# A change to a kernel

A Trainium2 kernel in raw Bass for eight cores. Each change is traced through the code before it is run; then its result is given, and at the end why.

## The inputs

From the reference program:

~~~python
kernel_name = 'mk_prb_d1_jaxref_1024_83de8c'
def setup_inputs(seed: int = 0):
    np.random.seed(seed)
    _w = jnp.asarray
    def _L0_attn_setup():
        import jax, jax.numpy as jnp
        import numpy as np
        DIM = 1024
        HEADS = 16
        HIDDEN = 2048
        EPS = 1e-06
        def _rmsnorm(x, scale):
            norm = jnp.linalg.norm(x, axis=-1, keepdims=True)
            return x * (scale * (x.shape[-1] ** 0.5 + EPS) / norm)
        key = jax.random.key(seed)
        ks = jax.random.split(key, 8)
        B, N, C = (4, 4096, DIM)
        s = 0.02
        return {'x': jax.random.normal(ks[0], (B, N, C), dtype=jnp.float32), 'scale1': jnp.ones((C,), jnp.float32), 'scale2': jnp.ones((C,), jnp.float32), 'gamma': jnp.ones((C,), jnp.float32), 'qkv_w': jax.random.normal(ks[1], (3 * C, C), jnp.float32) * s, 'proj_w': jax.random.normal(ks[2], (C, C), jnp.float32) * s, 'proj_b': jnp.zeros((C,), jnp.float32), 'conv1_w': jax.random.normal(ks[3], (HIDDEN, C), jnp.float32) * s, 'conv1_b': jnp.zeros((HIDDEN,), jnp.float32), 'conv2_w': jax.random.normal(ks[4], (C, HIDDEN), jnp.float32) * s, 'conv2_b': jnp.zeros((C,), jnp.float32)}
    _L0_attn_in = _L0_attn_setup()
    def _L0_ffn_setup():
        import jax, jax.numpy as jnp
        import numpy as np
        BLOCK = 16
        _GRID = jnp.array([0.0, 0.5, 1.0, 1.5, 2.0, 3.0, 4.0, 6.0], dtype=jnp.float32)
        _MID = jnp.array([0.25, 0.75, 1.25, 1.75, 2.5, 3.5, 5.0], dtype=jnp.float32)
        def fp4_quant_dequant(x):
            shape = x.shape
            xb = x.reshape(shape[:-1] + (shape[-1] // BLOCK, BLOCK))
            scale = jnp.max(jnp.abs(xb), axis=-1, keepdims=True) / 6.0
            scale = jnp.maximum(scale, jnp.float32(1e-12))
            xn = xb / scale
            idx = jnp.searchsorted(_MID, jnp.abs(xn))
            q = _GRID[idx] * jnp.sign(xn) * scale
            return q.reshape(shape)
        def fp4_linear(x, w):
            xq = fp4_quant_dequant(x)
            wq = fp4_quant_dequant(w)
            return jnp.einsum('bsk,nk->bsn', xq, wq)
        key = jax.random.key(seed)
        k1, k2, k3, k4 = jax.random.split(key, 4)
        H, I = (1024, 2816)
        x = jax.random.normal(k1, (4, 4096, H), dtype=jnp.float32)
        w_gate = jax.random.normal(k2, (I, H), dtype=jnp.float32) * 0.02
        w_up = jax.random.normal(k3, (I, H), dtype=jnp.float32) * 0.02
        w_down = jax.random.normal(k4, (H, I), dtype=jnp.float32) * 0.02
        return {'x': x, 'w_gate': w_gate, 'w_up': w_up, 'w_down': w_down}
    _L0_ffn_in = _L0_ffn_setup()
    _d = {
        "L0_attn_x": _L0_attn_in["x"],
        "L0_attn_scale1": _L0_attn_in["scale1"],
        "L0_attn_scale2": _L0_attn_in["scale2"],
        "L0_attn_gamma": _L0_attn_in["gamma"],
        "L0_attn_qkv_w": _L0_attn_in["qkv_w"],
        "L0_attn_proj_w": _L0_attn_in["proj_w"],
        "L0_attn_proj_b": _L0_attn_in["proj_b"],
        "L0_attn_conv1_w": _L0_attn_in["conv1_w"],
        "L0_attn_conv1_b": _L0_attn_in["conv1_b"],
        "L0_attn_conv2_w": _L0_attn_in["conv2_w"],
        "L0_attn_conv2_b": _L0_attn_in["conv2_b"],
        "L0_ffn_w_gate": _L0_ffn_in["w_gate"],
        "L0_ffn_w_up": _L0_ffn_in["w_up"],
        "L0_ffn_w_down": _L0_ffn_in["w_down"],
    }
    _x0 = _d["L0_attn_x"]
    _d["L0_attn_x"] = jax.random.normal(jax.random.fold_in(jax.random.key(seed), 1), (2, 8192, 1024), dtype=_x0.dtype)
    del _x0
    return _d
~~~

## The kernel

This version passes the check below. Parts that the changes do not touch are left out, as marked.

~~~python
import numpy as np
import ml_dtypes
from contextlib import ExitStack
import concourse.bass as bass
import concourse.mybir as mybir
from concourse.bass_utils import run_bass_kernel_spmd
F32 = mybir.dt.float32
BF16 = mybir.dt.bfloat16
AF = mybir.ActivationFunctionType
ALU = mybir.AluOpType
AX = mybir.AxisListType
BF = ml_dtypes.bfloat16
C = 1024
HID = 2048
IFF = 2816
NH = 16
# ... lines 17 to 22 left out
NSLOT = 4
SLOTB = 8704
OG0 = 12
class Waits:
    def __init__(self, engine):
        self.engine = engine
        self.seen = {}
    def wait_ge(self, sem, value):
        if self.seen.get(sem.num, 0) < value:
            self.engine.wait_ge(sem, value)
            self.seen[sem.num] = value
class Item:
    def __init__(self, kind, r, beat):
        self.kind = kind
        self.r = r
# ... lines 38 to 46 stand in the diff
    beats += [('qn', j) for j in range(8)]
    beats += [('proj', t) for t in range(T_own)]
    units = [('unit', (occ, u)) for occ in range(5) for u in range(T_own // 2)]
    units += [('unit', (5, u)) for u in range(T_own // 4)]
    convs = []
# ... lines 52 to 59 stand in the diff
        beats += convs[done:upto]
        done = upto
    beats += convs[done:]
    beats += [('drain', 0), ('drain', 1)]
    beats += [('down', t) for t in range(T_own)]
# ... lines 65 to 74 left out
    items = []
    cd = cp = 0.0
    for b, (kind, a) in enumerate(beats):
# ... lines 78 to 85 left out
        elif kind == 'fin':
            cd += 8.0
            cp += 12.0
        elif kind == 'qn':
            cd += 1.5
            cp += 2.0
        elif kind == 'proj':
# ... lines 93 to 106 stand in the diff
            k = jobs[0][0]
            if cd < dve.get(k, 0.0) or cp < pool[k]:
                break
            cd -= dve.get(k, 0.0)
            cp -= pool[k]
# ... lines 112 to 118 stand in the diff
def build_nc(S_batch, S_core):
    nc = bass.Bass('TRN2', target_bir_lowering=False)
    NGO = S_core // 512
    T_own = S_core // 128
    T_all = S_batch // 128
    NW = IFF // 128
    def din(name, shape, dt=F32):
        return nc.dram_tensor(name, shape, dt, kind='ExternalInput').ap()
    def dtmp(name, shape, dt):
        return nc.dram_tensor(name, shape, dt, kind='Internal').ap()
# ... lines 129 to 155 left out
    beats, items = make_plan(T_all, T_own)
    NB = len(beats)
# ... lines 158 to 171 stand in the diff
            loads[it.slot] += 1
            it.load = 16 * loads[it.slot]
        if it.quant:
            n_quant += 1
            it.q = n_quant
        if it.kind in 'gudxhp':
# ... lines 178 to 182 left out
        it.before = 16 * uses[it.slot]
        if it.kind != 'w':
            uses[it.slot] += 1
        it.store = 16 * uses[it.slot]
    item_of = {(it.kind, it.r): it for it in items}
    n_unit_pairs = 0
    pair0 = {}
    for kind, a in beats:
        if kind == 'unit':
            pair0[a] = n_unit_pairs
# ... lines 193 to 209 stand in the diff
    def sems(name, n):
        return [sem(f'{name}{i}') for i in range(n)]
    L_k = sems('l_wk', 8)
    L_v = sems('l_wv', 8)
    L_x = sems('l_x', 6)
    L_xn = sems('l_xn1_', 4)
# ... lines 216 to 223 stand in the diff
    L_xn2 = sems('l_xn2_', 2)
    L_rg = sems('l_rg', 2)
    L_xq = sem('l_xqT')
    L_cw = sems('l_cw', 6)
    L_x2T = sem('l_x2T')
    L_oat = sems('l_oat', 2)
    L_ob = sems('l_ob', 2)
    L_wd = sem('l_wd')
    L_hT = sems('l_hT', 2)
    L_yo = sems('l_yo', 4)
    L_y = sems('l_y', 4)
    A_fold0 = sem('a_fold0')
# ... lines 236 to 240 left out
    A_v = sem('a_v')
    A_qsq = sem('a_qsq')
# ... lines 243 to 245 left out
    A_c1 = sem('a_c1')
    A_xn = sem('a_xn')
    A_tr = sem('a_tr')
# ... lines 249 to 259 left out
    V_wk = sem('v_wk')
    V_wv = sem('v_wv')
    V_tr = sem('v_tr')
# ... lines 263 to 275 left out
    G_init = sem('g_init')
# ... lines 277 to 280 left out
    G_c2 = sem('g_c2')
    P_tr = sem('p_tr')
    P_k = sem('p_k')
    P_v = sem('p_v')
    P_q = sem('p_q')
    P_kv = sem('p_kv')
    P_den = sem('p_den')
    P_num = sem('p_num')
    P_pj = sem('p_pj')
# ... lines 290 to 294 left out
    B = [es.enter_context(nc.psum_tensor(f'ps{i}', [128, 512], F32)) for i in range(8)]
    def at(name, shape, dt, off):
        n = 4 if dt == F32 else 2
        for s in shape[1:]:
            n *= s
        assert SB_LO + off + n <= SB_HI, (name, SB_LO + off + n - SB_HI)
        return nc.alloc_sbuf_tensor_at(name, shape, dt, offset=SB_LO + off)
# ... lines 302 to 322 left out
    mv = lin('mv', [128, 2 * T_all], F32)
    lnb = [lin(f'lnb{i}', [128, 4], F32) for i in range(2)]
    rall = lin('rall', [128, T_all], F32)
    nall = lin('nall', [128, 16], F32)
    kvbd = lin('kvbd', [128, 1024], BF16)
    ksbd = lin('ksbd', [128, 1024], BF16)
# ... lines 329 to 339 stand in the diff
    for part, o in ((0, 64), (1, 80), (2, 96)):
        for kc in range(8):
            wq_[part, kc] = at(f'w{part}_{kc}', [128, C], BF16, A0 + (o + 2 * kc) * KB)
    stA = [at(f'stA{i}', [128, C], F32, A0 + i * 4 * KB) for i in range(8)]
    stB = [at(f'stB{i}', [128, C], F32, A0 + (48 + i * 4) * KB) for i in range(8)]
# ... lines 345 to 352 stand in the diff
               A0 + ((128 if g == 0 else 24 + 8 * g) + j) * KB) for j in range(8)]
           for g in range(NGO)]
    pj = [at(f'pj{kc}', [128, C], BF16, A0 + (80 + 2 * kc) * KB) for kc in range(8)]
    xo = [at(f'xo{i}', [128, C], F32, A0 + (96 + 4 * i) * KB) for i in range(4)]
    qsq = [at(f'qsq{i}', [128, 512], F32, A0 + (136 + 2 * i) * KB) for i in range(2)]
    zz = [at(f'zz{i}', [128, 512], F32, A0 + (140 + 2 * i) * KB) for i in range(2)]
    xn2 = [at(f'xn2_{i}', [128, C], BF16, A0 + (144 + 2 * i) * KB) for i in range(2)]
# ... lines 360 to 375 left out
    hqT = [[at(f'hqT{s}_{kc}', [128, 512], BF16,
               A0 + (hq0_at[kc] if s == 0 else 32 + kc) * KB) for kc in range(22)]
           for s in range(2)]
    yo = [at(f'yo{i}', [128, C], F32, SLOT0 + i * 4096) for i in range(4)]
    def blk(ap):
# ... lines 381 to 392 stand in the diff
    def n_rstd(p):
        return p + 1 + max(0, p + 1 - P_own)
# ... lines 395 to 398 left out
    NQ = 8 * NGO
    def sync_program(engine):
        sp = Waits(engine)
        def x_load(n):
            if n >= 6:
                sp.wait_ge(A_norm, n - 5)
                if n - 6 >= T_all - T_own:
                    sp.wait_ge(A_xn, n - 5 - (T_all - T_own))
            engine.dma_start(xb[n % 6][:], d_x[n * 128:(n + 1) * 128, :]
                             ).then_inc(L_x[n % 6], 16)
        def xT_load(n):
            sp.wait_ge(A_norm, n + 1)
            if n >= 16:
                sp.wait_ge(P_v, 2 * (n - 16) + 2)
            elif n >= 8:
                sp.wait_ge(V_wv, 8)
            else:
                sp.wait_ge(G_row, 2)
                sp.wait_ge(P_tr, 4)
            engine.dma_start(xT[(n // 4) % 4][:, :, (n % 4) * 128:(n % 4 + 1) * 128],
                             xn1[n % 4][:], transpose=True).then_inc(L_xn[n % 4], 16)
        def xo_load(t):
            if t >= 4:
                sp.wait_ge(L_oa[t % 4], 16 * (t // 4))
            else:
                sp.wait_ge(P_v, 2 * T_all)
# ... lines 425 to 427 left out
        def ring_load(occ, kcs):
            s, w = occ % 2, width(occ)
            for r in range(occ * 4, occ * 4 + w // 128):
                for k in 'gu':
                    it = item_of[k, r]
                    sp.wait_ge(L_st[it.slot], it.store)
            if occ == 0:
                sp.wait_ge(A_norm, T_all)
            elif occ == 1:
                sp.wait_ge(P_q, NQ)
            else:
                sp.wait_ge(P_up, pair0[occ - 1, 0])
            for kc in kcs:
                for m, dq in enumerate((d_wgq, d_wuq)):
                    engine.dma_start(ring[s][m][kc][:, 0:w],
                                     dq[occ * 512:occ * 512 + w, kc * 128:(kc + 1) * 128],
                                     transpose=True).then_inc(L_rg[s], 16)
# ... lines 445 to 450 stand in the diff
        def x2T_load(g):
            sp.wait_ge(L_xn2[0], 16 * (2 * g + 2))
            sp.wait_ge(L_xn2[1], 16 * (2 * g + 2))
            if g:
                sp.wait_ge(P_c1, 16 * g)
            else:
                sp.wait_ge(P_pj, 2 * 4)
# ... lines 458 to 461 left out
        def wd_load(n0, n1):
            for r in range(NW):
                it = item_of['d', r]
                sp.wait_ge(L_st[it.slot], it.store)
# ... lines 466 to 470 left out
        def hqT_load(g, k0, k1):
            for kc in range(k0, k1):
                occ = kc // 4
                us = [2 * g, 2 * g + 1] if occ < 5 else [g]
                for u in us:
                    sp.wait_ge(L_st[hitem[occ, u].slot], hitem[occ, u].store)
                if g >= 2:
                    sp.wait_ge(P_dn, 2 * (4 * (g - 2) + 4))
# ... lines 479 to 481 left out
        def cw_load(f):
            k = fold_st[f]
            if fold_before[f] is not None:
                e = fold_before[f]
                if e < 16:
                    sp.wait_ge(A_c1, e + 1)
                else:
                    sp.wait_ge(G_c2, e - 15)
            if k == 0:
                sp.wait_ge(A_q, NQ)
            elif k == 1:
                sp.wait_ge(V_oz, NQ)
            elif k == 2:
                sp.wait_ge(L_xn2[0], 16 * (T_own // 2))
                sp.wait_ge(L_xn2[1], 16 * (T_own // 2))
            else:
                sp.wait_ge(V_xn2, T_own)
                sp.wait_ge(G_xo, T_own)
# ... lines 500 to 503 left out
            engine.dma_start(cst[k][:], src).then_inc(L_cw[k], 16)
        engine.dma_start(ident[:], d_ident[:]).then_inc(L_id, 16)
# ... lines 506 to 515 stand in the diff
                    xT_load(n)
                    if n + 6 < T_all:
                        x_load(n + 6)
            elif kind == 'fin':
                for r in range(8):
                    it = item_of['p', r]
                    sp.wait_ge(L_st[it.slot], it.store)
                sp.wait_ge(P_k, 2 * T_all)
# ... lines 524 to 568 left out
    def scalar_program(engine):
        ac = Waits(engine)
        def fold0(kc):
            ac.wait_ge(L_k[kc], 16)
            ac.wait_ge(L_const[0], 16)
            engine.activation(wq_[1, kc][:], stA[kc][:], AF.Copy, scale=s1c[:, kc:kc + 1]
                              ).then_inc(A_fold0, 1)
        def rstd(p):
            var = mv[:, 4 * p:4 * p + 4].rearrange("p (i k) -> p i k", k=2)[:, :, 1]
            ln = lnb[p % 2]
            own = p >= P_own
            ac.wait_ge(V_ag, 2 * p + 2)
            ac.wait_ge(G_init, 2)
            engine.activation(ln[:, 0:2], var, AF.Ln).then_inc(A_ln, 1)
            if own:
                engine.activation(ln[:, 2:4], var, AF.Ln, bias=eps5[:]).then_inc(A_ln, 1)
            ac.wait_ge(A_ln, n_rstd(p))
            engine.activation(rall[:, 2 * p:2 * p + 2], ln[:, 0:2], AF.Exp, scale=-0.5
                              ).then_inc(A_rstd, 1)
            if own:
                c0 = 2 * (p - P_own)
                engine.activation(own_r[:, c0:c0 + 2], ln[:, 2:4], AF.Exp, scale=-0.5
                                  ).then_inc(A_rstd, 1)
        def norm(n):
# ... lines 593 to 598 left out
                ac.wait_ge(P_tr, n - 3)
            engine.activation(xn1[n % 4][:], xb[n % 6][:], AF.Identity, bias=nall[:, n % 16:n % 16 + 1],
# ... lines 601 to 607 stand in the diff
                ac.wait_ge(G_out, prev.pool)
            ac.wait_ge(V_own, r // 2 + 1)
            ac.wait_ge(A_rstd, n_rstd(n // 2))
            engine.activation(val[it.slot][:], xb[n % 6][:], AF.Identity,
                              bias=own_n[:, r:r + 1], scale=own_r[:, r:r + 1]
                              ).then_inc(A_xn, 1)
        def turned(n):
            ac.wait_ge(P_tr, n + 1)
            engine.copy(xT[0][:, 0:4, n * 128:(n + 1) * 128],
# ... lines 617 to 630 stand in the diff
                              cst[fold_st[f]][:], AF.Copy, scale=s2c[:, f // 2:f // 2 + 1]
                              ).then_inc(A_c1, 1)
        def k_square(t, hh):
# ... lines 634 to 655 stand in the diff
            if n >= 2:
                ac.wait_ge(A_q, n - 1)
            else:
                ac.wait_ge(L_xn[n], 16 * (T_all // 4 - 1))
            engine.activation(qsq[n % 2][:], B[q_bank(n)][:], AF.Square).then_inc(A_qsq, 1)
            ac.wait_ge(A_qsq, n + 1)
            if n == 0:
                ac.wait_ge(A_norm, T_all)
            engine.activation(phb[g][j][:], qsq[n % 2][:], AF.Exp, scale=-0.5
                              ).then_inc(A_q, 1)
        def item_g(it):
            sl = it.slot
            if it.quant:
                ac.wait_ge(V_u, it.q)
                if it.before:
                    ac.wait_ge(L_st[sl], it.before)
                engine.activation(mag[sl][:], val[sl][:], AF.Abs, scale=P22
                                  ).then_inc(A_abs, 1)
            elif it.kind == 'w':
                ac.wait_ge(L_job[sl], it.load)
                ac.wait_ge(V_wv, 8)
                engine.activation(wq_[0, it.r][:], val[sl][:], AF.Copy,
                                  scale=s1c[:, it.r:it.r + 1]).then_inc(A_fold, 1)
        def recip_den(g, j):
# ... lines 680 to 684 left out
            else:
                ac.wait_ge(L_xn[2 + n], 16 * (T_all // 4 - 1))
# ... lines 687 to 689 left out
            engine.activation(z[:], z[:], AF.Exp, scale=-1.0).then_inc(A_z, 1)
        def row_rms(t):
# ... lines 692 to 694 left out
            else:
                ac.wait_ge(A_kphi, T_all)
# ... lines 697 to 707 left out
                             ).then_inc(L_xn2[t % 2], 16)
        def y_load(t):
# ... lines 710 to 716 stand in the diff
                             ).then_inc(L_yo[t % 4], 16)
        for kc in range(8):
            engine.dma_start(stA[kc][:], d_qkvT[kc * 128:(kc + 1) * 128, C:2 * C]
                             ).then_inc(L_k[kc], 16)
        rstd(0)
# ... lines 722 to 727 left out
        rstd(1)
        for n in range(2, 4):
            norm(n)
        for b, (kind, a) in enumerate(beats):
            if kind == 'kv':
                t = a
# ... lines 734 to 751 stand in the diff
            elif kind == 'fin':
                for j in range(8):
# ... lines 754 to 769 left out
            elif kind == 'unit':
# ... lines 771 to 777 left out
                it = hitem[a]
# ... lines 779 to 786 stand in the diff
                            ac.wait_ge(G_out, prev.pool)
                    engine.activation(val[it.slot][:, k * w:(k + 1) * w],
                                      B[2 * (p % 3)][:, 0:w], AF.Silu).then_inc(A_silu, 1)
            elif kind == 'conv1':
                g, q = a
                for m in range(4 * q, 4 * q + 4):
# ... lines 793 to 796 left out
                    else:
                        ac.wait_ge(V_oz, NQ)
# ... lines 799 to 805 stand in the diff
            elif kind == 'drain' and a == 1:
# ... lines 807 to 820 left out
    def vector_program(engine):
        ve = Waits(engine)
        def stats(p):
            bn = bnb[p % 2]
            for i in range(2):
                n = 2 * p + i
                ve.wait_ge(L_x[n % 6], 16 * (n // 6 + 1))
# ... lines 828 to 830 left out
            ve.wait_ge(V_bn, 4 * p + 4)
# ... lines 832 to 870 left out
        def round_blocks(it):
            sl = it.slot
            ve.wait_ge(A_abs, it.q)
            engine.scalar_tensor_tensor(val[sl][:], mag[sl][:], M22, val[sl][:],
                                        ALU.max, ALU.add).then_inc(V_t, 1)
            ve.wait_ge(V_t, it.q)
# ... lines 877 to 879 left out
        def normalise_num(g, j):
            n = g * 8 + j
            ve.wait_ge(P_num, n + 1)
            ve.wait_ge(A_z, n + 1)
            engine.tensor_tensor(phb[g][j][:], B[2 * (n % 2)][:], zz[n % 2][:], ALU.mult
                                 ).then_inc(V_oz, 1)
        def add_x1(t):
            for hh in range(2):
                cs = slice(hh * 512, (hh + 1) * 512)
                ve.wait_ge(P_pj, 2 * t + hh + 1)
                ve.wait_ge(G_n, t + 1)
                engine.tensor_tensor(x1[t % 3][:, cs], B[4 + hh][:], x1[t % 3][:, cs], ALU.add
                                     ).then_inc(V_x1, 1)
        def scale_xn2(t):
            ve.wait_ge(A_r2, t + 1)
# ... lines 895 to 902 stand in the diff
                    if old:
                        round_blocks(old.pop(0))
            for it in old:
# ... lines 906 to 910 left out
        for kc in (0, 2, 4, 6):
            ve.wait_ge(L_k[kc], 16)
            ve.wait_ge(L_const[0], 16)
            engine.tensor_scalar(wq_[1, kc][:], stA[kc][:], s1c[:, kc:kc + 1], None, ALU.mult
                                 ).then_inc(V_wk, 1)
        stats(1)
        shift(1)
        for kc in range(8):
            ve.wait_ge(L_v[kc], 16)
# ... lines 920 to 924 left out
        for b, (kind, a) in enumerate(beats):
# ... lines 926 to 955 left out
            elif kind == 'unit':
# ... lines 957 to 960 left out
                for k in range(C // w):
                    p = pair0[a] + k
                    hv = val[it.slot][:, k * w:(k + 1) * w]
                    ve.wait_ge(A_silu, p + 1)
                    ve.wait_ge(P_up, p + 1)
                    engine.tensor_tensor(hv, hv, B[2 * (p % 3) + 1][:, 0:w], ALU.mult
                                         ).then_inc(V_h, 1)
            elif kind == 'conv2':
                for hh in range(2):
                    cs = slice(hh * 512, (hh + 1) * 512)
                    ve.wait_ge(P_c2, 2 * a + hh + 1)
                    ve.wait_ge(L_oat[a % 2], 16 * (a // 2 + 1))
                    engine.tensor_tensor(oat[a % 2][:, cs], B[6 + hh][:], oat[a % 2][:, cs],
                                         ALU.add).then_inc(V_oa, 1)
            elif kind == 'down':
                for hh in range(2):
                    cs = slice(hh * 512, (hh + 1) * 512)
                    ve.wait_ge(P_dn, 2 * a + hh + 1)
                    ve.wait_ge(L_yo[a % 4], 16 * (a // 4 + 1))
                    engine.tensor_tensor(yo[a % 4][:, cs], B[2 * (a % 4) + hh][:],
# ... lines 981 to 987 stand in the diff
        def src_of(it):
# ... lines 989 to 1008 left out
        def load(it):
            engine.dma_start(val[it.slot][:], src_of(it)).then_inc(L_job[it.slot], 16)
        def finish_item(it):
            sl = it.slot
            if it.quant:
                gp.wait_ge(V_r, it.q)
                engine.tensor_tensor(blk(out[sl][:]), blk(val[sl][:]),
                                     scl[sl][:].unsqueeze(2).broadcast_to([128, 64, QB]),
                                     ALU.mult).then_inc(G_out, 1)
                gp.wait_ge(G_out, it.pool)
            elif it.kind == 'p':
                gp.wait_ge(L_job[sl], it.load)
                gp.wait_ge(L_const[4], 16)
                if it.before:
                    gp.wait_ge(L_st[sl], it.before)
                engine.tensor_tensor(out[sl][:], val[sl][:], gam[:], ALU.mult
                                     ).then_inc(G_out, 1)
                gp.wait_ge(G_out, it.pool)
            else:
                gp.wait_ge(A_fold, it.fold)
            if it.kind == 'h':
                engine.dma_start(dst_of(it), out[sl][:].rearrange(
# ... lines 1031 to 1038 stand in the diff
            if t >= 3:
                gp.wait_ge(V_xn2, t - 2)
                gp.wait_ge(G_xo, t - 2)
            else:
                gp.wait_ge(A_kphi, T_all)
                gp.wait_ge(P_kv, T_all)
            engine.tensor_scalar(x1[t % 3][:], xo[t % 4][:], own_r[:, t:t + 1],
                                 own_n[:, t:t + 1], ALU.mult, ALU.add).then_inc(G_n, 1)
        def x_sum(t):
            gp.wait_ge(V_x1, 2 * t + 2)
            gp.wait_ge(G_n, t + 1)
            engine.tensor_tensor(xo[t % 4][:], x1[t % 3][:], xo[t % 4][:], ALU.add
                                 ).then_inc(G_xo, 1)
            gp.wait_ge(G_xo, t + 1)
            engine.dma_start(d_oa[t * 128:(t + 1) * 128, :], xo[t % 4][:]
                             ).then_inc(L_oa[t % 4], 16)
        def c2_fold(f):
            gp.wait_ge(P_pj, 2 * T_own)
            for k in range(4):
                gp.wait_ge(L_oa[k], 16 * (T_own // 4))
            gp.wait_ge(L_cw[fold_st[f]], 16 * fold_use[f])
            engine.tensor_tensor(c2[f - 16][:], cst[fold_st[f]][:], gam[:], ALU.mult
                                 ).then_inc(G_c2, 1)
        def oat_load(t):
            gp.wait_ge(L_oa[t % 4], 16 * (t // 4 + 1))
            if t >= 2:
                gp.wait_ge(L_ob[t % 2], 16 * (t // 2))
            else:
                gp.wait_ge(G_xo, T_own)
                gp.wait_ge(V_xn2, T_own)
                gp.wait_ge(A_c1, 16)
                gp.wait_ge(G_c2, 16)
            engine.dma_start(oat[t % 2][:], d_oa[t * 128:(t + 1) * 128, :]
                             ).then_inc(L_oat[t % 2], 16)
        def oat_store(t):
            gp.wait_ge(V_oa, 2 * t + 2)
            engine.dma_start(d_oa[t * 128:(t + 1) * 128, :], oat[t % 2][:]
                             ).then_inc(L_ob[t % 2], 16)
        engine.dma_start(s1c[:], d_s1c[:]).then_inc(L_const[0], 16)
        engine.memset(eps6[:], 1e-6).then_inc(G_init, 1)
# ... lines 1079 to 1085 stand in the diff
            engine.dma_start(stB[kc][:], d_qkvT[kc * 128:(kc + 1) * 128, 2 * C:3 * C]
                             ).then_inc(L_v[kc], 16)
# ... lines 1088 to 1094 stand in the diff
            if n:
                gp.wait_ge(G_row, n)
            engine.dma_start(rowt[:], d_b[:]).then_inc(L_row, 16)
            gp.wait_ge(L_row, 16 * (n + 1))
            gp.wait_ge(L_const[4], 16)
            engine.tensor_tensor(dst[:], rowt[:], gam[0:1, :], ALU.mult).then_inc(G_row, 1)
        for b, (kind, a) in enumerate(beats):
# ... lines 1102 to 1117 left out
            elif kind == 'drain' and a == 0:
                oat_store(T_own - 1)
# ... lines 1120 to 1128 stand in the diff
            xt, i = xT[(t // 4) % 4], t % 4
            for kc in range(8):
                mm = engine.matmul(bank[:], xt[:, kc, i * 128:(i + 1) * 128],
                                   wq_[part, kc][:, hh * 512:(hh + 1) * 512],
                                   start=kc == 0, stop=kc == 7)
            mm.then_inc(done, 1)
        def turn(n):
            pe.wait_ge(L_id, 16)
            pe.wait_ge(A_norm, n + 1)
            if n >= 2:
                pe.wait_ge(A_tr, n - 1)
                pe.wait_ge(V_tr, n - 1)
# ... lines 1141 to 1146 left out
        def query(g, j):
            n = g * 8 + j
            if n == 0:
                pe.wait_ge(A_fold, 8)
# ... lines 1151 to 1157 stand in the diff
                pe.wait_ge(A_qsq, n - 3)
            else:
                pe.wait_ge(A_qsq, n - 1)
            for kc in range(8):
                mm = engine.matmul(B[q_bank(n)][:], wq_[0, kc][:, j * 128:(j + 1) * 128],
                                   xT[g][:, kc, :], start=kc == 0, stop=kc == 7)
            mm.then_inc(P_q, 1)
# ... lines 1165 to 1171 stand in the diff
                                   kp[:, j * 128:(j + 1) * 128], ve[:, j * 130:(j + 1) * 130],
                                   start=t == 0 and sl == 0,
                                   stop=t == T_all - 1 and j in (2, 5, 7))
            mm.then_inc(P_kv, 1)
        def num_den(g, j):
# ... lines 1177 to 1179 left out
            if n >= 2:
                pe.wait_ge(A_den, n - 1)
# ... lines 1182 to 1188 stand in the diff
                          start=True, stop=True).then_inc(P_num, 1)
        def proj_half(t, hh):
# ... lines 1191 to 1202 left out
            engine.matmul(B[4 + hh][:], ones1[:], gpb[:, hh * 512:(hh + 1) * 512],
                          start=False, stop=True).then_inc(P_pj, 1)
        turn(0)
        turn(1)
        for b, (kind, a) in enumerate(beats):
            if kind == 'kv':
                t = a
                if t < 4:
                    pe.wait_ge(A_tr, t + 1)
# ... lines 1212 to 1239 stand in the diff
                num_den(0, a)
            elif kind == 'proj':
# ... lines 1242 to 1249 left out
            elif kind == 'unit':
# ... lines 1251 to 1255 left out
                for k in range(nt):
# ... lines 1257 to 1262 left out
                    elif p < 2:
                        pe.wait_ge(A_den, NQ)
                        pe.wait_ge(V_oz, NQ)
# ... lines 1266 to 1329 left out
def _get_nc(S_batch, S_core):
    key = (S_batch, S_core)
    if key not in _NC_CACHE:
        _NC_CACHE[key] = build_nc(S_batch, S_core)
    return _NC_CACHE[key]
def kernel(L0_attn_x, L0_attn_scale1, L0_attn_scale2, L0_attn_gamma,
# ... lines 1336 to 1339 left out
    B, S, _ = x.shape
# ... lines 1341 to 1361 left out
    for c in range(n_cores):
# ... lines 1363 to 1365 left out
        rest = np.concatenate([x[b, :q * S_core], x[b, (q + 1) * S_core:]])
# ... lines 1367 to 1376 left out
~~~

## The check

Each version is built for the chip and then run in the instruction-level simulator with its race detector on. The run must end, and the outputs must be finite and agree with the reference within bounds. A version can fail by a data race, a semaphore race, a deadlock, NaN or inf, wrong values, a read of memory that it has not written, or a refusal by the build. The simulator fills memory that was never written with NaN and refuses most reads of bytes that still belong to an earlier tile.

## Change 1, to the kernel above

~~~diff
--- before.py
+++ after.py
@@ -38,9 +38,11 @@
         self.beat = beat
 def stat_beat(p):
     return p - 2 if p < 6 else 2 * p - 8
+def rstd_beat(p):
+    return stat_beat(p) + (0 if p < 6 else 1)
 def norm_beat(n):
     p = n // 2
-    return stat_beat(p) + 1 + (n % 2 if p >= 6 else 0)
+    return rstd_beat(p) + 1 + (n % 2 if p >= 6 else 0)
 def make_plan(T_all, T_own):
     beats = [('kv', t) for t in range(T_all)]
     beats += [('fin', 0)]
@@ -52,8 +54,8 @@
     for g in range(T_own // 4):
         convs += [('conv1', (g, q)) for q in range(4)]
         convs += [('conv2', 4 * g + i) for i in range(4)]
-    beats += units[:12]
-    rest, tail, done = units[12:], 8, 0
+    beats += units[:7]
+    rest, tail, done = units[7:], 8, 0
     for k, u in enumerate(rest):
         beats.append(u)
         upto = (k + 1) * (len(convs) - tail) // len(rest)
@@ -93,14 +95,14 @@
             cd += 3.8 if a < T_own // 2 else 0.5
             cp += 2.4 if a < T_own // 2 else 0.0
         elif kind == 'unit':
-            cd -= 0.4
+            cd -= 1.0
             cp += 4.2
             items.append(Item('h', a, b))
         elif kind == 'conv1':
-            cd += 6.9
+            cd += 6.0
             cp += 6.9
         elif kind == 'conv2':
-            cd += 5.4
+            cd += 4.6
             cp += 5.0
         room = 3
         while jobs and room and kind != 'unit':
@@ -112,7 +114,7 @@
             items.append(Item(k, jobs[0][1], b))
             jobs.pop(0)
             room -= 1
-        cd = min(cd, 10.0)
+        cd = min(cd, 8.0)
         cp = min(cp, 10.0)
     assert not jobs, jobs
     return beats, items
@@ -158,14 +160,24 @@
     first_beat = {}
     for b, (kind, a) in enumerate(beats):
         first_beat.setdefault(kind, b)
-    by_beat = [[] for _ in range(NB + 1)]
+    last_kv = first_beat['fin'] - 1
+    by_beat = [[] for _ in range(NB + 2)]
+    by_round = [[] for _ in range(NB + 3)]
     n_quant = n_pool = n_fold = 0
-    uses = [0] * NSLOT
-    loads = [0] * NSLOT
+    uses = [0] * (NSLOT + 2)
+    loads = [0] * (NSLOT + 2)
+    user = [None] * (NSLOT + 2)
     for n, it in enumerate(items):
         it.n = n
-        it.slot = n % NSLOT
+        free = NSLOT + 2 if it.beat <= last_kv - 2 else NSLOT
+        it.slot = min(range(free), key=lambda k: (user[k].n if user[k] else -1, k))
+        it.prev, it.next = user[it.slot], None
+        if it.prev:
+            it.prev.next = it
+        user[it.slot] = it
         by_beat[it.beat].append(it)
+        it.round_beat = it.beat + (2 if it.beat < last_kv else 1)
+        by_round[it.round_beat].append(it)
         it.quant = it.kind in 'gudxh'
         it.load = 0
         if it.kind not in 'hx':
@@ -193,17 +205,23 @@
             n_unit_pairs += 2 if a[0] < 5 else 4
     unit_order = [a for kind, a in beats if kind == 'unit']
     hitem = {a: item_of['h', a] for a in unit_order}
-    fold_st = [f % 2 if f < 8 else f % 6 for f in range(32)]
+    fold_st = [f % 6 if f < 18 else 4 + f % 2 for f in range(32)]
     fold_before = [max([e for e in range(f) if fold_st[e] == fold_st[f]], default=None)
                    for f in range(32)]
     fold_use = [sum(fold_st[e] == fold_st[f] for e in range(f + 1)) for f in range(32)]
+    fold_last = [max(f for f in range(32) if fold_st[f] == k) for k in range(6)]
     fold_loads, fold_ops = {}, {}
-    f = 0
-    for b, (kind, a) in enumerate(beats):
-        if f < 32 and (kind == 'unit' or kind == 'proj' and a >= T_own - 4):
-            fold_loads[b] = [f, f + 1]
-            fold_ops[b + 1] = [f, f + 1]
-            f += 2
+    f, b = 0, first_beat['unit']
+    for k in [2, 4] + [3] * 4 + [2] * 7:
+        if f == 0:
+            fold_loads[b - 3] = [0, 1]
+            fold_ops[b] = [0, 1]
+        else:
+            fold_loads[b] = list(range(f, f + k))
+            fold_ops[b + 1] = list(range(f, f + k))
+            b += 1
+        f += k
+    assert f == 32, f
     es = ExitStack()
     def sem(name):
         return es.enter_context(nc.semaphore(name=name))
@@ -216,8 +234,8 @@
     L_const = sems('l_const', 5)
     L_id = sem('l_ident')
     L_row = sem('l_row')
-    L_job = sems('l_job', NSLOT)
-    L_st = sems('l_st', NSLOT)
+    L_job = sems('l_job', NSLOT + 2)
+    L_st = sems('l_st', NSLOT + 2)
     L_pj = sem('l_pj')
     L_xo = sems('l_xo', 4)
     L_oa = sems('l_oa', 4)
@@ -329,11 +347,12 @@
     SLOT0 = cur[0]
     A0 = SLOT0 + NSLOT * SLOTB
     KB = 1024
-    val = [at(f'val{i}', [128, C], F32, SLOT0 + i * SLOTB) for i in range(NSLOT)]
-    mag = [at(f'mag{i}', [128, C], F32, SLOT0 + i * SLOTB + 4096) for i in range(NSLOT)]
-    out = [at(f'out{i}', [128, C], BF16, SLOT0 + i * SLOTB + 4096) for i in range(NSLOT)]
-    scl = [at(f'scl{i}', [128, 64], F32, SLOT0 + i * SLOTB + 8192) for i in range(NSLOT)]
-    inv = [at(f'inv{i}', [128, 64], F32, SLOT0 + i * SLOTB + 8448) for i in range(NSLOT)]
+    slot_at = [SLOT0 + i * SLOTB for i in range(NSLOT)] + [A0, A0 + SLOTB]
+    val = [at(f'val{i}', [128, C], F32, o) for i, o in enumerate(slot_at)]
+    mag = [at(f'mag{i}', [128, C], F32, o + 4096) for i, o in enumerate(slot_at)]
+    out = [at(f'out{i}', [128, C], BF16, o + 4096) for i, o in enumerate(slot_at)]
+    scl = [at(f'scl{i}', [128, 64], F32, o + 8192) for i, o in enumerate(slot_at)]
+    inv = [at(f'inv{i}', [128, 64], F32, o + 8448) for i, o in enumerate(slot_at)]
     xqT = [at(f'xqT{kc}', [128, S_core], BF16, A0 + kc * 4 * KB) for kc in range(8)]
     xT = [at(f'xT{s}', [128, 8, 512], BF16, A0 + (32 + 8 * s) * KB) for s in range(4)]
     wq_ = {}
@@ -345,8 +364,10 @@
     xb = [at(f'xb{i}', [128, C], F32, A0 + (112 + 4 * i) * KB) for i in range(6)]
     xn1 = [at(f'xn1_{i}', [128, C], BF16, A0 + (136 + 2 * i) * KB) for i in range(4)]
     ksq = [at(f'ksq{i}', [128, C], F32, A0 + (144 + 4 * i) * KB) for i in range(2)]
-    kphi = [at(f'kphi{i}', [128, C], BF16, A0 + (152 + 2 * i) * KB) for i in range(2)]
-    vext = [at(f'vext{i}', [128, NH * 65], BF16, A0 + 156 * KB + 2080 * i) for i in range(2)]
+    kphi = [at(f'kphi{i}', [128, C], BF16, A0 + (152 + 2 * i if i < 2 else 18) * KB)
+            for i in range(3)]
+    vext = [at(f'vext{i}', [128, NH * 65], BF16,
+               A0 + (156 * KB + 2080 * i if i < 2 else 20 * KB)) for i in range(3)]
     rowt = at('rowt', [1, C], F32, A0 + 40 * KB)
     ident = at('ident', [128, 128], BF16, A0 + 44 * KB)
     phb = [[at(f'phb{g}_{j}', [128, 512], BF16,
@@ -381,12 +402,17 @@
         return ap.rearrange("p (a b) -> p a b", b=QB)
     def width(occ):
         return 512 if occ < 5 else 256
+    def kv_bank(t, k):
+        return (0, 1, 2, 3, 7)[(4 * t + k) % 5]
     def q_bank(n):
-        return n % 4 if n < 8 else 6 + n % 2
+        return (2, 3, 1, 0)[n % 4] if n < 8 else 6 + n % 2
     P_own = OG0 * 2
     stats_of = {}
     for p in range(2, T_all // 2):
         stats_of.setdefault(stat_beat(p), []).append(p)
+    rstds_of = {}
+    for p in range(2, T_all // 2):
+        rstds_of.setdefault(rstd_beat(p), []).append(p)
     norms_of = {}
     for n in range(4, T_all):
         norms_of.setdefault(norm_beat(n), []).append(n)
@@ -445,6 +471,9 @@
         def xqT_load(kc):
             for t in range(T_own):
                 it = item_of['x', t]
+                sp.wait_ge(L_st[it.slot], it.store)
+            sp.wait_ge(P_kv, T_all)
+            for it in user[NSLOT:]:
                 sp.wait_ge(L_st[it.slot], it.store)
             engine.dma_start(xqT[kc][:], d_xq[:, kc * 128:(kc + 1) * 128],
                              transpose=True).then_inc(L_xq, 16)
@@ -506,10 +535,11 @@
         x_load(0)
         x_load(1)
         sp.wait_ge(L_k[3], 16)
-        for n in range(2, 6):
+        x_load(2)
+        x_load(3)
+        sp.wait_ge(L_v[5], 16)
+        for n in range(4, 10):
             x_load(n)
-        for n in range(4):
-            x_load(n + 6)
         for b, (kind, a) in enumerate(beats):
             if kind == 'kv':
                 for n in norms_of.get(b, []):
@@ -601,7 +631,7 @@
                               scale=rall[:, n:n + 1]).then_inc(A_norm, 1)
         def own_norm(r):
             n, it = T_all - T_own + r, item_of['x', r]
-            prev = items[it.n - NSLOT]
+            prev = it.prev
             if prev.kind == 'w':
                 ac.wait_ge(A_fold, prev.fold)
             else:
@@ -617,14 +647,7 @@
                         B[4 + 2 * (n % 2)][:].rearrange("p (k c) -> p k c", c=128)
                         ).then_inc(A_tr, 1)
         def c1_fold(f):
-            if f < 2:
-                ac.wait_ge(P_pj, 2 * 8)
-            elif f == 4:
-                ac.wait_ge(P_pj, 2 * 12)
-            elif f == 8:
-                ac.wait_ge(P_pj, 2 * T_own)
-            elif f == 12:
-                ac.wait_ge(P_q, NQ)
+            ac.wait_ge(P_pj, 2 * T_own)
             ac.wait_ge(L_cw[fold_st[f]], 16 * fold_use[f])
             ac.wait_ge(L_const[1], 16)
             engine.activation(c1[f // 2][:, (f % 2) * C:(f % 2 + 1) * C],
@@ -634,22 +657,22 @@
             ac.wait_ge(P_k, 2 * t + hh + 1)
             if t >= 2:
                 ac.wait_ge(A_kphi, t - 1)
-            engine.activation(ksq[t % 2][:, hh * 512:(hh + 1) * 512], B[hh][:], AF.Square
+            engine.activation(ksq[t % 2][:, hh * 512:(hh + 1) * 512], B[kv_bank(t, hh)][:], AF.Square
                               ).then_inc(A_ksq, 1)
         def k_phi(t):
             ac.wait_ge(A_ksq, 2 * t + 2)
-            if t >= 2:
-                ac.wait_ge(P_kv, t - 1)
-            engine.activation(kphi[t % 2][:], ksq[t % 2][:], AF.Exp, scale=-0.5
+            if t >= 3:
+                ac.wait_ge(P_kv, t - 2)
+            engine.activation(kphi[t % 3][:], ksq[t % 2][:], AF.Exp, scale=-0.5
                               ).then_inc(A_kphi, 1)
         def v_copy(t, hh):
             ac.wait_ge(P_v, 2 * t + hh + 1)
-            ac.wait_ge(G_init, 6)
-            if t >= 2:
-                ac.wait_ge(P_kv, t - 1)
-            engine.copy(vext[t % 2][:].rearrange("p (h e) -> p h e", e=65)
+            ac.wait_ge(G_init, 6 if t < 2 else 7)
+            if t >= 3:
+                ac.wait_ge(P_kv, t - 2)
+            engine.copy(vext[t % 3][:].rearrange("p (h e) -> p h e", e=65)
                         [:, hh * 8:hh * 8 + 8, 0:64],
-                        B[2 + hh][:].rearrange("p (h e) -> p h e", e=64)).then_inc(A_v, 1)
+                        B[kv_bank(t, 2 + hh)][:].rearrange("p (h e) -> p h e", e=64)).then_inc(A_v, 1)
         def q_phi(g, j):
             n = g * 8 + j
             ac.wait_ge(P_q, n + 1)
@@ -710,7 +733,7 @@
             if t >= 4:
                 ac.wait_ge(L_y[t % 4], 16 * (t // 4))
             else:
-                for it in items[-NSLOT:]:
+                for it in user[:NSLOT]:
                     ac.wait_ge(L_st[it.slot], it.store)
             ac.wait_ge(L_ob[t % 2], 16 * (t // 2 + 1))
             engine.dma_start(yo[t % 4][:], d_oa[t * 128:(t + 1) * 128, :]
@@ -734,18 +757,18 @@
                 k_square(t, 0)
                 k_square(t, 1)
                 k_phi(t)
-                for p in stats_of.get(b, []):
-                    rstd(p)
                 if t == 0:
                     turned(2)
                     turned(3)
                 ns = norms_of.get(b, [])
+                v_copy(t, 0)
                 for n in ns[:1]:
                     norm(n)
-                v_copy(t, 0)
                 v_copy(t, 1)
                 for n in ns[1:]:
                     norm(n)
+                for p in rstds_of.get(b, []):
+                    rstd(p)
                 for n in ns:
                     if n >= T_all - T_own:
                         own_norm(n - (T_all - T_own))
@@ -779,8 +802,8 @@
                 for k in range(C // w):
                     p = pair0[a] + k
                     ac.wait_ge(P_gate, p + 1)
-                    if k == 0 and it.n >= NSLOT:
-                        prev = items[it.n - NSLOT]
+                    if k == 0:
+                        prev = it.prev
                         if prev.kind == 'w':
                             ac.wait_ge(A_fold, prev.fold)
                         else:
@@ -799,7 +822,11 @@
                         ac.wait_ge(L_xn2[0], 16 * (T_own // 2))
                         ac.wait_ge(L_xn2[1], 16 * (T_own // 2))
                         ac.wait_ge(G_xo, T_own)
-                        ac.wait_ge(G_c2, 16)
+                        e = fold_last[m // 4]
+                        if e < 16:
+                            ac.wait_ge(A_c1, e + 1)
+                        else:
+                            ac.wait_ge(G_c2, e - 15)
                     ac.wait_ge(L_const[2], 16)
                     engine.activation(hdT[m][:], B[6 + m % 2][:], AF.Gelu,
                                       bias=c1bc[:, m:m + 1]).then_inc(A_gelu, 1)
@@ -895,8 +922,7 @@
             engine.tensor_scalar(xn2[t % 2][:], x1[t % 3][:], ssq[:, t:t + 1], None, ALU.mult
                                  ).then_inc(V_xn2, 1)
         def jobs(b):
-            old = list(by_beat[b - 1]) if b else []
-            old = [it for it in old if it.quant]
+            old = [it for it in by_round[b] if it.quant]
             for it in by_beat[b]:
                 if it.quant:
                     scale_blocks(it)
@@ -981,7 +1007,7 @@
                                          yo[a % 4][:, cs], ALU.add).then_inc(V_y, 1)
             jobs(b)
             if kind == 'kv':
-                for p in stats_of.get(b, []):
+                for p in rstds_of.get(b, []):
                     shift(p)
     def gpsimd_program(engine):
         gp = Waits(engine)
@@ -1031,8 +1057,8 @@
                     "p (i c) -> p i c", c=width(it.r[0]))).then_inc(L_st[sl], 16)
             elif it.kind != 'w':
                 engine.dma_start(dst_of(it), out[sl][:]).then_inc(L_st[sl], 16)
-            if it.n + NSLOT < len(items) and items[it.n + NSLOT].kind not in 'hx':
-                load(items[it.n + NSLOT])
+            if it.next and it.next.kind not in 'hx':
+                load(it.next)
         def x_norm(t):
             gp.wait_ge(L_xo[t % 4], 16 * (t // 4 + 1))
             gp.wait_ge(V_own, T_own // 2)
@@ -1079,7 +1105,7 @@
         engine.memset(eps5[:], 1e-5).then_inc(G_init, 1)
         engine.memset(kvbd[:], 0.0).then_inc(G_init, 1)
         engine.memset(ksbd[:], 0.0).then_inc(G_init, 1)
-        for v in vext:
+        for v in vext[:2]:
             engine.memset(v[:], 1.0).then_inc(G_init, 1)
         gp.wait_ge(L_k[5], 16)
         for kc in range(8):
@@ -1088,7 +1114,11 @@
         engine.dma_start(s2c[:], d_s2c[:]).then_inc(L_const[1], 16)
         engine.dma_start(c1bc[:], d_c1bc[:]).then_inc(L_const[2], 16)
         engine.dma_start(ones1[:], d_ones1[:]).then_inc(L_const[3], 16)
-        for it in items[:NSLOT]:
+        gp.wait_ge(L_v[5], 16)
+        gp.wait_ge(V_wk, 4)
+        gp.wait_ge(A_fold0, 4)
+        engine.memset(vext[2][:], 1.0).then_inc(G_init, 1)
+        for it in items[:NSLOT + 2]:
             load(it)
         engine.dma_start(gam[:], d_gamma.partition_broadcast(128)).then_inc(L_const[4], 16)
         for n, (d_b, dst) in enumerate(((d_pb, gpb), (d_c2b, gc2b))):
@@ -1120,9 +1150,8 @@
             for f in fold_ops.get(b, []):
                 if f >= 16:
                     c2_fold(f)
-            if b:
-                for it in by_beat[b - 1]:
-                    finish_item(it)
+            for it in by_round[b]:
+                finish_item(it)
     def tensor_program(engine):
         pe = Waits(engine)
         def project(bank, t, part, hh, done):
@@ -1151,7 +1180,7 @@
             if n < 2:
                 pe.wait_ge(A_ksq, 2 * T_all - 1 + n)
             elif n < 4:
-                pe.wait_ge(A_v, 2 * T_all - 3 + n)
+                pe.wait_ge(A_v, 2 * T_all - 6 + 2 * n)
             elif n in (8, 9):
                 pe.wait_ge(V_kv, 12)
             elif n < 8:
@@ -1165,7 +1194,7 @@
         def kv(t):
             pe.wait_ge(A_kphi, t + 1)
             pe.wait_ge(A_v, 2 * t + 2)
-            kp, ve = kphi[t % 2], vext[t % 2]
+            kp, ve = kphi[t % 3], vext[t % 3]
             for j in range(8):
                 bank, sl = B[4 + j // 3], j % 3
                 mm = engine.matmul(bank[:, sl * 130:(sl + 1) * 130],
@@ -1182,7 +1211,7 @@
                 pe.wait_ge(V_oz, n - 1)
             else:
                 pe.wait_ge(V_kv, 12)
-                pe.wait_ge(A_qsq, 6 + 2 * n)
+                pe.wait_ge(A_qsq, 8)
             engine.matmul(B[pb + 1][:], ksbd[:, j * 128:(j + 1) * 128], phb[g][j][:],
                           start=True, stop=True).then_inc(P_den, 1)
             engine.matmul(B[pb][:], kvbd[:, j * 128:(j + 1) * 128], phb[g][j][:],
@@ -1212,28 +1241,36 @@
                     pe.wait_ge(V_tr, t + 1)
                 else:
                     pe.wait_ge(L_xn[t % 4], 16 * (t // 4))
+                if t == 0:
+                    pe.wait_ge(V_wk, 4)
+                    pe.wait_ge(A_fold0, 4)
+                if t >= 2:
+                    pe.wait_ge(A_v, 2 * (t - 2) + 2)
+                project(B[kv_bank(t, 0)], t, 1, 0, P_k)
                 if t:
                     pe.wait_ge(A_ksq, 2 * (t - 1) + 1)
-                else:
-                    pe.wait_ge(V_wk, 4)
-                    pe.wait_ge(A_fold0, 4)
-                project(B[0], t, 1, 0, P_k)
+                project(B[kv_bank(t, 1)], t, 1, 1, P_k)
+                if t >= 2:
+                    kv(t - 2)
                 if t:
                     pe.wait_ge(A_ksq, 2 * (t - 1) + 2)
-                project(B[1], t, 1, 1, P_k)
-                if t:
-                    kv(t - 1)
                 else:
                     turn(2)
                     turn(3)
+                    pe.wait_ge(A_tr, 4)
+                    pe.wait_ge(V_tr, 4)
                     pe.wait_ge(V_wv, 8)
-                project(B[2], t, 2, 0, P_v)
-                project(B[3], t, 2, 1, P_v)
+                project(B[kv_bank(t, 2)], t, 2, 0, P_v)
+                if t:
+                    pe.wait_ge(A_v, 2 * (t - 1) + 1)
+                project(B[kv_bank(t, 3)], t, 2, 1, P_v)
             elif kind == 'fin':
                 query(0, 0)
+                kv(T_all - 2)
                 query(0, 1)
+                query(0, 2)
                 kv(T_all - 1)
-                for j in range(2, 8):
+                for j in range(3, 8):
                     query(0, j)
             elif kind == 'qn':
                 query(1, a)
~~~

### Trace

1. The diff in order, with S_core=2048, T_own=16, T_all=64, NGO=4, NQ=32.
- `rstd_beat`: rstd, shift and norms of p>=6 move one beat later.
- `make_plan`: 7 units before the convs instead of 12; job credits change.
- Slots: two extra (4, 5), least-recently-used choice, `it.prev`/`it.next`, `by_round` two beats later in the kv phase.
- Folds: `fold_st`, `fold_last`, a new table of loads and ops; `L_job`, `L_st` grow by two each.
- Addresses: slots 4 and 5 at A0..A0+17408, `kphi[2]` at 18 KB, `vext[2]` at 20 KB.
- PSUM: `kv_bank` rotates over 0,1,2,3,7; `q_bank` is permuted; kv lags two tiles.
- Sync: later x loads; `xqT_load` gets more waits. Scalar: new order, fold waits, hdT waits. GpSimd: later initial loads, memset of `vext[2]`. Tensor: new waits.

2. Statistics beats. p=2..5: rstd at 0..3, norms one later. p=6: stats 4, rstd 5, norms 12 and 13 at beats 6 and 7. p=31: stats 54, rstd 55, norms 56 and 57. From there n is at beat n-6, so tile t is normed six beats before its projection. `x_load(n + 6)` follows norm n; stats(p) at 2p-8 need x 2p+1, issued with norm 2p-5 at beat 2p-11. The initial loads are 0..9, and beat 1 issues 10, so none repeats. Scalar runs rstd after the norms; a beat's norms belong to earlier pairs, whose shift ran in an earlier Vector beat. This closes.

3. Rotating banks. Tile t, half k has s=4t+k, and the former user of its bank is s-5. k=0: (t-2,3), read by `v_copy(t-2,1)`; the wait is `A_v` 2(t-2)+2. k=1: (t-1,0), `A_ksq` 2(t-1)+1. k=2: (t-1,1), `A_ksq` 2(t-1)+2. k=3: (t-1,2), `A_v` 2(t-1)+1. All four waits stand before the matching `project`. Tile 0 uses 0,1,2,3; tile 1 uses 7,0,1,2. Bank 7 was a turn bank; PE now waits `A_tr` 4 and `V_tr` 4 within tile 0. Accumulators are B[4 + j//3], banks 4 to 6, so no first matmul of a projection clears their bits: the Trainium skill's PSUM page limits that clearing to the output's own bank. Scalar reads `kv_bank(t, hh)` and `kv_bank(t, 2 + hh)`, the same banks.

4. The fin beat. Tile 63 has s=252, banks 2,3,7,0; tile 62 has 3,7,0,1. Query 0 takes bank 2, last (63,0), wait `A_ksq` 127. Query 1 takes bank 3, (63,1), wait 128. Query 2 takes bank 1, (62,3), which needs `A_v` 126; 128-6+4=126. Query 3 takes bank 0, (63,3), needs 128; 128-6+6=128. Queries 4..7 repeat 2,3,1,0 behind `A_qsq` n-3. Query 9 uses bank 7, last read at `A_v` 127; PE has already waited 128. `num_den` 0 uses banks 0 and 1, last filled by queries 7 and 6, so `A_qsq` 8 is needed and present.

5. Three kphi and vext buffers. `k_phi(t)` waits `P_kv` t-2, meaning kv(t-3) is finished, the former reader of buffer t%3. PE issues kv(t-3) in tile t-1, before anything that needs k_phi(t). kv(t-2) in tile t waits `A_kphi` t-1 and `A_v` 2t-2. kv 62 and 63 are in fin, so `P_kv` reaches 64. No cycle.

6. Does `vext[2]` hold ones in its 65th columns? The memset is `G_init` number 7: two eps, kvbd, ksbd, two vext, then this. `v_copy` for t>=2 waits 7. The bytes 20480..22559 lay in stA[5]; GpSimd waits `V_wk` 4 and `A_fold0` 4, all eight folds, before the memset and the six loads. `kphi[2]` lies in stA[4]; PE's `V_wk` wait precedes `P_k`, which precedes `k_phi(2)`. Slot 5 ends at 17408, below 18432. All close.

7. Hand-over to xqT, which covers 0..32 KB. `xqT_load` waits all x stores, `P_kv` 64 (kphi[2], vext[2] read out) and the last store of the users of slots 4 and 5. If such a user is a 'w', no store exists; but PE waits `A_fold` 8 in query 0 before kv(63), so `P_kv` 64 implies it. GpSimd waits `G_out` before it issues each store, so reads of val and scl are over too.

8. Slot reuse against the later rounding. Can `scale_blocks(it)` wait for a load that needs a round placed after it? Six slots and a two-beat lag would stick if three consecutive kv beats held three items each: item i would follow old[i], rounded only after it. From the printed total (66 g/u/d, 8 p, 8 w, 16 x over roughly 90 kv, fin, qn and proj beats) the rate is near one to two a beat. Own tiles add one x per beat at 43..58; with one job beside it, the previous user is three beats back. The credit for a kv beat is left out, so this is not fully certain. At the edge, items at 62 and 63 use slots 0..3 and both round at 64; with one each, fin's third item follows 62's, rounded after fin's first. With two each, fin's first would wait on a round behind it; the printed rate speaks against that.

9. Order of counts. `round_beat` is monotone in n (62 and 63 both to 64), so V_r, G_out and `it.pool` stay in item order. The first six items get slots 0..5, matching `items[:NSLOT + 2]`; each later load follows its predecessor's finish, and `it.load` counts per slot. `user[:NSLOT]` gives the last occupants for `y_load`.

10. Folds: 2+4+12+14=32. Loads relative to the first unit: 0,1 three beats earlier; 2..5 at 0; 6..8 at 1; 9..11 at 2; 12..14 at 3; 15..17 at 4; then pairs to beat 11. f=8 waits fold 2, done by Scalar in beat 1 from a load of beat 0. f=18 waits fold 16, `G_c2` 1; f=20 waits fold 18, `G_c2` 3. No load waits for an op whose own load is later. `c1_fold` now waits `P_pj` 32 for every f, no earlier than any of the older waits, and PE finishes queries before that.

11. hdT. cst[0..3] end with folds 12..15, `A_c1` 13..16; hdT[m] waits `fold_last[m // 4]`. At 1 KB against 4 KB this fits if hdT lies over cst in order; those addresses are left out. c1 is complete at beat 5.

12. Does a conv come before the c2 folds? 24·2//37=1, so conv1 (0,0) is beat 9 and (0,1) beat 12, while c2 ops reach beat 12. Scalar no longer waits `G_c2` 16 for m<16, which removes that cycle. `oat_load` for t<2 still waits `G_c2` 16 on GpSimd, which itself issues the folds: if it stood in beat 9 it would hang. Its call site is left out; conv2 comes well after beat 12. The sync handling of `fold_loads` in beat 9, a conv beat, is also left out; the GpSimd loop is generic.

13. Weighing: the banks, the triple buffers and the overlays all agree in number with their waits. The riskiest new access is query 2 into bank 1 before kv(63), closed by `A_v` 2 * T_all - 6 + 2 * n. What remains is a possible deadlock in unprinted call sites or the unprinted plan, not shown by any printed line. The forecast is a pass.

Verdict before the run: it passes the check (chance of passing: 77 in 100).

### Result

The version passed the check. It also gave the right result on a Trainium2 chip.

## Why change 1 passed

A near version failed with a data race:

~~~text
RaceCondition: Single-core race (core 0)
WRITE(xqT4_98) without proper synchronization with prior op READ(kphi2_160) which is PE instruction #2585, but this WRITE is only synchronized with PE instructions through #2576. The current op is SDMA packets on HWDGE queue of SP (qSPDynamicHW) engines 0,1,2,3,4,5,6,7,8,9,10,11,12,13,14,15 (#141 on engine 0).
Prior Instruction I-10126 :  PE Matmult out=[dt.float32@ps4_set:[[512, 128], [1, 130]]] in=[dt.bfloat16@vext2_163_set:[[1040, 128], [1, 130]], dt.bfloat16@kphi2_160_set:[[1024, 128], [1, 128]]] start_tensor_calc=False stop_tensor_calc=False tile_size=(128, 128) tile_position=(0, 0) 
[cut]
~~~

From that version to this one:

~~~diff
--- before.py
+++ after.py
@@ -473,4 +473,7 @@
                 it = item_of['x', t]
                 sp.wait_ge(L_st[it.slot], it.store)
+            sp.wait_ge(P_kv, T_all)
+            for it in user[NSLOT:]:
+                sp.wait_ge(L_st[it.slot], it.store)
             engine.dma_start(xqT[kc][:], d_xq[:, kc * 128:(kc + 1) * 128],
                              transpose=True).then_inc(L_xq, 16)
~~~

The place where the near version broke is the reuse of A0..A0+32 KB. `kphi[2]` lies at A0+18 KB, bytes 18432 to 20479, inside `xqT[4]`, bytes 16384 to 20479. `vext[2]` starts at 20480, inside `xqT[5]`. Slots 4 and 5 fill bytes 0 to 17407.

62 % 3 = 2, so `kv(T_all - 2)` reads `kphi[2]` and `vext[2]` in the fin beat, after `query(0, 0)`. The near version's `xqT_load` waited only for the stores of the x items, which say nothing of that matmul. Its message names the pair: the write of xqT4 by SP's DMA and PE #2585 reading kphi2 and vext2, with SP synchronized only through #2576. That #2585 belongs to tile 62 is likely; the message names no tile.

`sp.wait_ge(P_kv, T_all)` closes it: `P_kv` rises once per tile on the last kv matmul, so 64 means tiles 62 and 63 have been read. The loop over `user[NSLOT:]` covers the last stores from slots 4 and 5; a version with only one of the two waits was not run.

The deciding rule, from the Trainium skill's architecture page, is that engines synchronize only through semaphores.

The trace in hindsight. The forecast was right. Step 7 decided it: it names the P_kv 64 wait and the last stores of slots 4 and 5, the lines the near version lacked. 

Step 13 ranked query 2 into bank 1 as riskiest; the near version shows a fault at the xqT hand-over instead. Step 8 rested on an estimated item rate, since the credit for a kv beat is left out. Step 11 rested on unprinted hdT addresses, and step 12 on an unprinted `oat_load` call site. The simulator's pass settles these doubts for the simulator, as no deadlock or race was reported; the chip separately gave the right result.

To carry over. When a change puts an added buffer or slot into bytes that a later DMA overwrites, make that DMA's engine wait for the buffer's last reader, counted to the last tile, and for the last store out of each added slot.
